# A change to a kernel

A Trainium2 kernel in raw Bass. Each change is traced through the code before it is run; then its result is given, and at the end why.

## The inputs

The reference program's inputs, by name, type and shape:

~~~text
L0_attn_x: float32 [4, 1024, 512]
L0_attn_conv_w: float32 [512, 1, 4]
L0_attn_conv_b: float32 [512]
L0_attn_xproj_w: float32 [160, 512]
L0_attn_dtproj_w: float32 [512, 128]
L0_attn_dtproj_b: float32 [512]
L0_attn_A_log: float32 [512, 16]
L0_attn_D_skip: float32 [512]
L0_ffn_Wg1: float32 [8, 512]
L0_ffn_Wg2: float32 [8, 8]
L0_ffn_Wup: float32 [8, 256, 512]
L0_ffn_bup: float32 [8, 256]
L0_ffn_Wdown: float32 [8, 512, 256]
L0_ffn_bdown: float32 [8, 512]
L0_c: float32 [4, 512]
L0_wmod: float32 [512, 3072]
~~~

## The kernel

This version passes the check below. Parts that the changes do not touch are left out, as marked.

~~~python
import concourse.bass as bass
from concourse import mybir
from contextlib import ExitStack
from collections import Counter
T, D, NS, NC = 4096, 512, 16, 8
CT, FT = 512, 256
NE, NM = 8, 16
NF = 2 * NC
W = 4 * NS
NDA, NDB, NG = 2, 4, 3
NH, NWD = 3, 3
LAG = 6
F0 = 24
EMPTIED = {"rows": ("mod", "mod"), "gbrows": ("gbcp", "gb0"), "tr": ("hm", "hm"),
           "bcp": ("bct", "bct"), "ct": ("ctm", "ctm"), "dtp": ("dtt", "dtt"), "dz": ("m", "m"),
           "ftr": ("fev", "fev"), "r1": ("r12", "tg"), "r2": ("r22", "lg"), "r5": ("r52", "stt"),
           "flip": ("acc", "acc")}
ATTENTION = {
    "ldx": -5, "sta": (7, 9, 11, 13), "nma": 15, "stb": (17, 19, 21, 23), "rsa": 25, "pad": 19, "xn": (27, 29, 29, 31), "tr": (31, 35, 39, 43),
    "hm": (33, 37, 41, 45), "u3": (35, 39, 43, 47), "hc": 47, "ldxp": 47, "lddt": 65, "bcp": 61, "bcq": (63, 67, 69),
    "bct": 71, "bw": 73, "ct": 73, "ctm": 75, "dtp": 71, "dtq": (75, 77, 79), "dtt": 81, "ug": (83, 85, 87, 89),
    "dz": (89, 93, 97, 101), "ab": (91, 95, 99, 103), "m": (91, 95, 99, 103), "ex": (93, 97, 101, 105), "ln": 107,
    "del": (109, 113, 117, 121), "du": (111, 115, 119, 123), "ud": (113, 117, 121, 125)}
TAPS = [(37, 0, 2, None), (41, 0, 1, None), (45, 1, 2, None), (47, 0, 0, 45), (49, 2, 2, None), (51, 1, 1, 49),
        (53, 3, 2, None), (55, 2, 1, 53), (57, 1, 0, None), (59, 3, 1, 57), (61, 2, 0, None), (63, 3, 0, 61)]
ROUTER = {
# ... lines 27 to 35 left out
PAIR = {"sr": -4, "wd": -4, "up": (0, 2), "th": (4, 4), "ys": (4, 4), "t1": (6, 6), "g": (8, 10), "dn": (12, 14),
        "to": (16, 16), "fin": (18, 18), "out": (20, 20), "gbl": 18, "xa": 22}
FAST = {"sr": -4, "wd": -4, "up": (0, 2), "th": (4, 4), "ys": (4, 4), "t1": (4, 4), "g": (6, 8), "dn": (10, 10),
        "to": (16, 16), "fin": (18, 18), "out": (20, 20), "gbl": 18, "xa": 22}
PAIRS = [49 + 8 * p for p in range(16)]
FAST_PAIRS = [49 + 6 * p for p in range(16)]
TAIL_PAIRS = [49 + 8 * p for p in range(16)]
FIRST = ((7, ("gbclamp",)), (17, ("rows", 4)), (19, ("mod", 4)), (21, ("rows", 3)), (23, ("mod", 3)), (25, ("late",)),
         (27, ("bdh",)), (29, ("bdl",)),
         (41, ("xa", 1, 0)), (41, ("xa", 1, 1)), (43, ("xa", 2, 1)), (45, ("gbl", 0)))
SKIP0 = ((2, 6), (3, 8), (0, 14), (1, 18))
SKIP = ((2, 0), (3, 6), (0, 14), (1, 18))
def attention_places(c):
    at = []
    for what, places in ATTENTION.items():
        if what == "ldx" and c < 2:
            continue
        if what == "bcq" or what == "dtq":
            at += [(h, (what, c, kk + 1)) for kk, h in enumerate(places)]
        elif isinstance(places, tuple):
            at += [(h, (what, c, dt)) for dt, h in enumerate(places)]
        else:
            at.append((places, (what, c)))
    for h, dt, tap, scaled in TAPS:
        at += [(h, ("conv", c, dt, tap))] if scaled is None else [(scaled, ("cvs", c, dt, tap)), (h, ("cva", c, dt, tap))]
    return at
def router_places(cs):
    at = []
    for what, places in ROUTER["even" if cs % 2 == 0 else "last" if cs // 2 == NC - 2 else "odd"].items():
        if isinstance(places, tuple):
            at += [(h, (what, cs, i)) for i, h in enumerate(places)]
        else:
            at.append((places, (what, cs)))
    return at
def ffn_places(cs, p):
    c, odd = divmod(cs, 2)
    pair = FAST if c == NC - 2 else PAIR
    b = (FAST_PAIRS if c == NC - 2 else TAIL_PAIRS if c == NC - 1 else PAIRS)[NE * odd + p]
    at = [(b + pair["sr"], ("sr", cs, p)), (b + pair["wd"], ("wd", cs, p))]
    for what in ("up", "th", "ys", "t1", "g"):
        at += [(b + h, (what, cs, 2 * p + i)) for i, h in enumerate(pair[what])]
    for i, h in enumerate(pair["dn"]):
        at += [(b + h, ("dn", cs, 2 * p + i, 0)), (b + h, ("dn", cs, 2 * p + i, 1))]
    if p == NE - 1:
        for what in ("to", "fin", "out"):
            at += [(b + h, (what, cs, j)) for j, h in enumerate(pair[what])]
        if odd and c % 2 and c < NC - 1:
            at.append((b + pair["gbl"], ("gbl", c // 2 + 1)))
        if c + 2 + odd < NC:
            at.append((b + pair["xa"], ("xa", c + 2 + odd, odd)))
    return at
# ... lines 87 to 99 left out
def schedule():
    places = {}
    def place(h, task):
        places.setdefault(h, []).append(task)
    for dt in range(4):
# ... lines 105 to 108 left out
    for h, task in FIRST:
# ... lines 110 to 115 left out
            place(8 * i - 3, ("wu", i))
    for c in range(1, NC):
        for h, task in attention_places(c):
            place(2 * W * (c - 1) + h, task)
    for cs in range(NF):
        for h, task in router_places(cs):
            place(2 * W * (cs // 2 + 1) + h, task)
    for cs in range(NF):
        for p in range(NE):
            for h, task in ffn_places(cs, p):
                place(2 * W * (cs // 2 + 1) + h, task)
    for c in range(0, NC, 2):
        for n in range(NS):
            place(2 * W * c + 8 * n + 11, ("st", c, n))
    turns, sums = {}, {}
    for i in range(W * NC):
        c, n, j = i // W, i // 4 % NS, i % 4
        turns.setdefault(i + LAG, []).append(("flip", c, n, j))
    for c in range(NC):
        for j, h in SKIP if c else SKIP0:
            turns.setdefault(W * c + h // 2, []).append(("flip", c, -1, j))
    for s, flips in turns.items():
        sums[s + 1] = [("acc", *k) for _, *k in flips]
    def unit(i):
        return i // W, i // 4 % NS, i % 4
    order = head()
# ... lines 142 to 155 left out
def adaln_kernel(nc, x, pvec, alog, ct, wmod, xpT, dtT, wg1T, wg2T, wupT, bup, wdT, bdn, out):
    f32, f32r, u32 = mybir.dt.float32, mybir.dt.float32r, mybir.dt.uint32
    ALU, ACT = mybir.AluOpType, mybir.ActivationFunctionType
    EPS = 1e-5
    ctx = ExitStack()
    with ctx:
        def sb(name, shape, dt=f32):
            return ctx.enter_context(nc.sbuf_tensor(name, shape, dt))
        ACC = sb("ACC", [128, 10, D])
        U = sb("U", [128, 4, CT])
        DELP = sb("DELP", [128, 2, 4, CT + 3])
        DEL = DELP[:, :, :, 3:CT + 3]
        DU = sb("DU", [128, 2, 4, CT])
        BR = sb("BR", [128, 2, CT])
        DB = sb("DB", [128, NDB, CT])
        H = sb("H", [128, NH, 4, CT])
        G = sb("G", [128, NG, FT])
        TY = sb("TY", [128, 4 * FT])
        XT = sb("XT", [128, 4 * D])
        XH = XT[:, 0:4 * FT]
        TO = XT[:, 4 * FT:4 * D].rearrange("p (j d) -> p j d", j=2)
        TH = TY[:, 0:2 * FT].rearrange("p (s t) -> p s t", s=2)
        YS = TY[:, 2 * FT:4 * FT].rearrange("p (s t) -> p s t", s=2)
        SR = sb("SR", [128, 2, FT])
        H2H = sb("H2H", [128, 2, 4, FT], f32r)
        H2L = sb("H2L", [128, 2, 4, FT], f32r)
        WUH = sb("WUH", [128, 4, 2048], f32r)
        WUL = sb("WUL", [128, 4, 2048], f32r)
        WD = sb("WD", [128, NWD, 2, D])
        GB = sb("GB", [128, D])
        PV = sb("PV", [128, 4, 7])
        BUP = sb("BUP", [128, NM])
        BUPH = sb("BUPH", [128, NM])
        AN = sb("AN", [128, 4, NS])
        MOD = sb("MOD", [128, 5, 4, 4])
        DGA = sb("DGA", [128, 4, 4])
        WG1 = sb("WG1", [128, 4, NE])
        WG2 = sb("WG2", [NE, NE])
        BDN = sb("BDN", [96, D], f32r)
        ID = sb("ID", [128, 128])
        ONE = sb("ONE", [128, 1])
        MH = sb("MH", [128, 4])
        IO = sb("IO", [128, 104])
        CTM = sb("CTM", [128, 2, 4, NS])
        ST = sb("ST", [128, NS, 4])
        HC = sb("HC", [128, 4, 3])
        ABS, AMV, ARS, ANM = [sb(f"NA{i}", [128, 4, k]) for i, k in enumerate((6, 2, 1, 1))]
        ASM, ANG, ASQ = [sb(f"NB{i}", [128, 4]) for i in range(3)]
        FSM, FNG, FSQ = [sb(f"NG{i}", [128, 2]) for i in range(3)]
        FRS, FNM = [sb(f"NF{i}", [128, 2, 1]) for i in range(2)]
        JUNK = sb("JUNK", [128, 3, D])
        LG = sb("LG", [128, 2, NE])
        MX = sb("MX", [128, 2, NE])
        IX = sb("IX", [128, 2, NE], u32)
        IXF = sb("IXF", [128, 2, NE])
        RS = sb("RS", [128, 4, 2])
        DM, PE1, P1, P2 = [RS[:, i] for i in range(4)]
        S1 = sb("S1", [128, 2, 104])
        S2 = sb("S2", [128, 2, 104])
        SHI = sb("SHI", [128, 2, NE], f32r)
        STT = sb("STT", [104, FT])
        STR = sb("STR", [96, FT], f32r)
        XN2 = XH.rearrange("p (j d) -> p j d", j=2)
        H2F = XH.rearrange("p (j d t) -> p d j t", j=2, d=4)
        HHV, HLV = [[z[:, h].rearrange("p d (j t) -> p d j t", j=2) for h in range(2)] for z in (H2H, H2L)]
        WS = [XH, TY[:]]
        TG, SCT, BDX = STT[0:NE], STT[96:96 + NE], XT[0:96, 4 * FT:4 * FT + D]
        banks = [ctx.enter_context(nc.psum_tensor(f"pb{i}", [128, 512], f32)) for i in range(8)]
        DA, DN = banks[0:2], banks[6:8]
        bscr = nc.dram_tensor("bscr", [NC, NS, CT], f32).ap()
        sscr = nc.dram_tensor("sscr", [2 * NC, NE, FT], f32).ap()
        gscr = nc.dram_tensor("gscr", [4, D], f32).ap()
# ... lines 228 to 231 left out
        CTX = H[:, 1, 3, 0:16].rearrange("p (k b) -> p k b", k=4)
        SC = ST[:, 12:16]
        MT1, MT2 = H[:, 1, 3, 32:48], H[:, 1, 3, 48:64]
        WD0 = WD[:, 0:2].rearrange("p r k d -> p (r k) d")
        WM = [WD0, H[:, 2], XT[:].rearrange("p (k d) -> p k d", k=4), WD0, DEL[:, 1], DU[:, 1]]
# ... lines 237 to 239 left out
        nth, tally = {}, Counter()
        for task in order:
# ... lines 242 to 244 left out
        bank_of, freed = {}, {}
        held, last = {b: None for b in range(2, 8)}, {b: -1 for b in range(2, 8)}
        for task in order:
# ... lines 248 to 253 left out
        S = {}
        for name in ("id0", "id", "one", "mh", "io", "sc0", "sc", "an0", "an", "buph", "modp", "mod",
# ... lines 256 to 264 left out
            S[name] = ctx.enter_context(nc.semaphore(f"s_{name}"))
        def work_bank(eng, task):
            past = freed[task]
            if past is not None:
                sem = next(sem for done, sem in EMPTIED.values() if done == past[0])
                eng.wait_ge(S[sem], nth[past] * (2 if sem in ("fev", "stt") else 1))
            return banks[bank_of[task]]
        def tap_done(eng, c, dt, tap):
            sem = "conv" if ("conv", c, dt, tap) in nth else "cva"
            eng.wait_ge(S[sem], nth[sem, c, dt, tap])
        def up_of(m):
            return banks[5][:, m % 2 * FT:m % 2 * FT + FT]
        def acc_tile(c, j):
            return ACC[:, 2 * (c % 2) + j] if j < 2 else ACC[:, 4 + 2 * (c % 3) + j - 2]
        def shift(g, dt, c):
            return MOD[:, g, dt, c // 2:c // 2 + 1]
        def par(dt, k):
            return PV[:, dt, k:k + 1]
        def xn_of(c):
            return DU[:, c % 2]
        def hm_of(c):
            return DELP[:, c % 2]
        def xp_of(c):
            return xn_of(c)[:, 0:2].rearrange("p k t -> p (k t)")[:, 0:640].rearrange("p (k e) -> p k e", k=4)
        def bct_of(c):
            return xn_of(c)[0:32, 2]
        def dtt_of(c):
            return xn_of(c)[:, 3]
        def slot(c, n, q):
            return (c * NS + n) * 4 + q
        block = ctx.enter_context(nc.Block())
        @block.sync
        def _(eng):
            for task in order:
                what, *k = task
                if what == "begin":
                    eng.dma_start(CTX, ct).then_inc(S["d_ctx"], 16)
                    eng.dma_start(DU[:, 0], x_v[0]).then_inc(S["d_x"], 16)
                    eng.dma_start(PV[:], pvec).then_inc(S["d_pv"], 16)
                    eng.dma_start(WM[1], wm_v[1]).then_inc(S["d_wm1"], 16)
                    eng.dma_start(WM[0], wm_v[0]).then_inc(S["d_wm0"], 16)
                    eng.dma_start(AN[:], alog).then_inc(S["d_alog"], 16)
                    eng.dma_start(WM[2], wm_v[2]).then_inc(S["d_wm2"], 16)
                elif what == "ldb":
# ... lines 309 to 311 left out
                elif what == "ldc":
# ... lines 313 to 319 left out
                    for r in (0, 32, 64):
                        eng.dma_start(BDX[r:r + NE], bdn).then_inc(S["d_bdn"], 16)
                elif what == "ldx":
                    c = k[0]
                    if c == 1:
                        eng.wait_ge(S["gbp"], 1)
                    else:
                        eng.wait_ge(S["dbu"], slot(c - 2, NS - 1, 3) + 1)
                    eng.dma_start(xn_of(c), x_v[c]).then_inc(S["d_x"], 16)
                elif what == "ldxp":
                    eng.wait_ge(S["tr"], nth["tr", k[0], 3])
                    eng.dma_start(xp_of(k[0]), xpT.rearrange("(k p) e -> p k e", p=128)).then_inc(S["d_xp"], 16)
                elif what == "lddt":
# ... lines 333 to 336 left out
                    if c % 2 == 0:
                        eng.wait_ge(S["hc"], c // 2 + 1)
                    eng.dma_start(DEL[:, c % 2, 3], dtT).then_inc(S["d_dtp"], 16)
                elif what == "bw":
                    eng.wait_ge(S["bct"], k[0] + 1)
                    eng.dma_start(bscr[k[0]], bct_of(k[0])[0:16, :]).then_inc(S["d_bw"], 16)
                elif what == "br":
                    c, n = k
                    if n == 0:
                        eng.wait_ge(S["d_bw"], 16 * (c + 1))
                    if c * NS + n >= 2:
                        eng.wait_ge(S["dbu"], slot(c, n - 2, 3) + 1)
                    eng.dma_start(BR[:, n % 2], bscr[c, n:n + 1, :].to_broadcast([128, CT])).then_inc(
                        S[f"d_br{n % 2}"], 16)
                elif what == "xa":
                    c, h = k
                    t = (4 + 2 * (c % 3)) if h else 2 * (c % 2)
                    if (c, h) == (2, 1):
                        eng.wait_ge(S["d_gs"], 16)
                    if c >= 2 + h:
# ... lines 357 to 362 left out
                elif what == "gbl":
# ... lines 364 to 366 left out
                    else:
                        eng.wait_ge(S["to"], 8 * b)
                    eng.dma_start(GB[:], gscr[b:b + 1, :].to_broadcast([128, D])).then_inc(S["d_gb"], 16)
                elif what == "wu":
                    i = k[0]
# ... lines 372 to 409 left out
        def _(eng):
            for task in order:
# ... lines 412 to 474 left out
                elif what == "del" and k[0]:
                    c, dt = k
                    eng.wait_ge(S["m"], nth["m", c, dt])
                    eng.wait_ge(S["ln"], 4 * c + dt + 1)
                    eng.tensor_tensor(DEL[:, c % 2, dt], DEL[:, c % 2, dt], xn_of(c)[:, dt], ALU.add).then_inc(
                        S["del"], 1)
                elif what == "du" and k[0]:
                    c, dt = k
                    eng.wait_ge(S["ug"], nth["ug", c, dt])
                    eng.wait_ge(S["del"], nth["del", c, dt])
                    eng.tensor_tensor(DU[:, c % 2, dt], DEL[:, c % 2, dt], U[:, dt], ALU.mult).then_inc(S["du"], 1)
                elif what == "hl":
                    cs, i = k
# ... lines 488 to 491 left out
                    eng.tensor_tensor(HLV[cs % 2][:, d], H2F[:, d], HHV[cs % 2][:, d].bitcast(f32),
                                      ALU.subtract).then_inc(S["hl"], 1)
                elif what == "wlo":
                    i, half = k
                    kk, h = divmod(i, 2)
                    sl = slice(h * 1024 + half * 512, h * 1024 + half * 512 + 512)
                    eng.wait_ge(S["whi"], i + 1)
                    eng.tensor_tensor(WUL[:, kk, sl], WS[h][:, half * 512:half * 512 + 512], WUH[:, kk, sl].bitcast(f32),
                                      ALU.subtract).then_inc(S["wlo"], 1)
                elif what == "sel1":
                    cs = k[0]
                    if cs == 0:
                        eng.wait_ge(S["io"], 5)
                    else:
                        eng.wait_ge(S["r5"], cs)
                    eng.wait_ge(S["rt"], 9 * cs + 8)
                    for j in range(2):
                        eng.tensor_scalar(S1[:, j], IO[:], IXF[:, j, 0:1], P1[:, j:j + 1], ALU.is_equal,
                                          ALU.mult).then_inc(S["sel"], 1)
                elif what == "sel2":
                    cs = k[0]
                    eng.wait_ge(S["rt"], 9 * cs + 9)
                    for j in range(2):
                        eng.tensor_scalar(S2[:, j], IO[:], IXF[:, j, 1:2], P2[:, j:j + 1], ALU.is_equal,
                                          ALU.mult).then_inc(S["sel"], 1)
                    eng.wait_ge(S["sel"], 7 * cs + 4)
                    eng.tensor_tensor(S1[:], S1[:], S2[:], ALU.add).then_inc(S["sel"], 1)
                    eng.wait_ge(S["sel"], 7 * cs + 5)
                    eng.tensor_copy(SHI[:], S1[:, :, 0:NE]).then_inc(S["sel"], 1)
                    eng.wait_ge(S["sel"], 7 * cs + 6)
                    eng.tensor_tensor(S1[:, :, 32:32 + NE], S1[:, :, 0:NE], SHI[:].bitcast(f32), ALU.subtract).then_inc(
                        S["sel"], 1)
                elif what == "dbu":
                    c, n, q = k
                    i = slot(c, n, q)
                    if n == 0:
                        eng.wait_ge(S["du"], nth["du", c, q])
                    if q == 0:
                        eng.wait_ge(S[f"d_br{n % 2}"], 16 * ((c * NS + n) // 2 + 1))
                    if i >= NDB:
                        eng.wait_ge(S["scan"], i - NDB + 1)
                    eng.tensor_tensor(DB[:, i % NDB], DU[:, c % 2, q], BR[:, n % 2], ALU.mult).then_inc(S["dbu"], 1)
                elif what == "frs":
                    cs = k[0]
                    eng.wait_ge(S["fsq"], 2 * (cs + 1))
                    eng.tensor_scalar(FRS[:, :, 0], FSQ[:], 1.0 / D, EPS, ALU.mult, ALU.add).then_inc(S["frs"], 1)
                    eng.wait_ge(S["frs"], 3 * cs + 1)
                    eng.tensor_tensor(FRS[:, :, 0], FRS[:, :, 0], MH[:, 0:2], ALU.pow).then_inc(S["frs"], 1)
                    eng.wait_ge(S["frs"], 3 * cs + 2)
                    eng.tensor_tensor(FNM[:, :, 0], FNG[:], FRS[:, :, 0], ALU.mult).then_inc(S["frs"], 1)
                elif what == "g":
                    cs, m = k
# ... lines 544 to 546 left out
                    if i >= NG:
                        eng.wait_ge(S["dn1"], i - NG + 1)
                    eng.tensor_tensor(G[:, i % NG], TH[:, m % 2], YS[:, m % 2], ALU.mult).then_inc(S["g"], 1)
                elif what == "fin":
                    cs, j = k
                    acc = acc_tile(cs // 2, 2 * (cs % 2) + j)
                    eng.wait_ge(S["to"], nth["to", cs, j])
                    eng.tensor_tensor(acc, acc, TO[:, j], ALU.add).then_inc(S["fin"], 1)
        @block.scalar
        def _(eng):
            squares = []
            def square_out(eng, sem):
                if len(squares) >= 3:
                    old = squares[-3]
                    eng.wait_ge(S[old], squares[:-2].count(old))
                squares.append(sem)
                return JUNK[:, (len(squares) - 1) % 3]
            for task in order:
                what, *k = task
                if what == "begin":
                    eng.wait_ge(S["d_ctx"], 16)
                    eng.activation(SC, CTX, ACT.Tanh, scale=0.5).then_inc(S["sc0"], 1)
                elif what == "decay":
                    eng.wait_ge(S["d_alog"], 16)
                    eng.activation(AN[:], AN[:], ACT.Exp).then_inc(S["an0"], 1)
                elif what == "gbcp":
                    eng.wait_ge(S["gbp"], 1)
                    eng.activation(GR0, banks[bank_of["gbrows",]][0:4, :], ACT.Copy).then_inc(S["gb0"], 1)
                elif what == "sta" and k[0]:
                    c, j = k
                    if j == 0:
                        eng.wait_ge(S["d_x"], 16 * (c + 1))
                    eng.activation(xn_of(c)[:, j], xn_of(c)[:, j], ACT.Copy, accum_out=ASM[:, j:j + 1]).then_inc(S["asm"], 1)
                elif what == "stb":
                    c, j = k
                    eng.wait_ge(S["ang"], c)
                    eng.activation(square_out(eng, "asq"), xn_of(c)[:, j], ACT.Square, bias=ANG[:, j:j + 1],
                                   accum_out=ASQ[:, j:j + 1]).then_inc(S["asq"], 1)
                elif what == "fst":
                    cs, j = k
                    c, jj = cs // 2, 2 * (cs % 2) + j
                    eng.wait_ge(S["acc"], nth["acc", c, NS - 1, jj])
                    eng.activation(acc_tile(c, jj), acc_tile(c, jj), ACT.Copy, accum_out=FSM[:, j:j + 1]).then_inc(
                        S["fsm"], 1)
                elif what == "fsu":
                    cs, j = k
                    eng.wait_ge(S["fng"], cs + 1)
                    eng.activation(square_out(eng, "fsq"), acc_tile(cs // 2, 2 * (cs % 2) + j), ACT.Square,
# ... lines 595 to 601 left out
                elif what == "hm":
# ... lines 603 to 609 left out
                    eng.activation(hm_of(c)[:, dt, 3:515], banks[bank_of["tr", c, dt]][:], ACT.Identity,
                                   scale=shift(1, dt, c), bias=shift(0, dt, c)).then_inc(S["hm"], 1)
                elif what == "u3":
                    c, dt = k
# ... lines 614 to 652 left out
                elif what == "m" and k[0]:
                    c, dt = k
                    if dt == 0 and c % 2 == 0:
                        eng.wait_ge(S["hc"], c // 2 + 1)
                    eng.activation(DEL[:, c % 2, dt], banks[bank_of["dz", c, dt]][:], ACT.Relu, bias=par(dt, 5)).then_inc(
                        S["m"], 1)
                elif what == "ex":
                    c, dt = k
                    eng.wait_ge(S["ab"], nth["ab", c, dt])
                    eng.activation(xn_of(c)[:, dt], xn_of(c)[:, dt], ACT.Exp, scale=-1.0).then_inc(S["ex"], 1)
                elif what == "ln":
                    c = k[0]
# ... lines 665 to 669 left out
                elif what == "ug":
                    c, dt = k
                    if dt == 0:
                        eng.wait_ge(S["dtp"], c + 1)
                    eng.activation(U[:, dt], U[:, dt], ACT.Copy, scale=shift(2, dt, c)).then_inc(S["ug"], 1)
                elif what == "ud":
                    c, dt = k
                    if c == 0 and dt == 0:
                        eng.wait_ge(S["dga"], 1)
                    eng.wait_ge(S["du"], nth["du", c, dt])
                    eng.activation(U[:, dt], U[:, dt], ACT.Copy, scale=par(dt, 6) if c else DGA[:, dt, 0:1]).then_inc(
                        S["ud"], 1)
                elif what == "da":
                    c, n, q = k
                    i = slot(c, n, q)
                    if i == 0:
                        eng.wait_ge(S["an"], 1)
                    if n == 0:
                        eng.wait_ge(S["del"], nth["del", c, q])
                    if i >= NDA:
                        eng.wait_ge(S["scan"], i - NDA + 1)
                    eng.activation(DA[i % NDA][:], DEL[:, c % 2, q], ACT.Exp, scale=AN[:, q, n:n + 1]).then_inc(
                        S["da"], 1)
                elif what == "st":
                    c, n = k
                    if c == 0 and n == 12:
                        eng.wait_ge(S["modp"], 5)
                    eng.wait_ge(S["scan"], slot(c, n, 3) + 1)
                    eng.activation(ST[:, n], H[:, (c * NS + n) % NH, :, CT - 1], ACT.Copy).then_inc(S["st"], 1)
                elif what == "whi":
                    i = k[0]
                    kk, h = divmod(i, 2)
                    eng.wait_ge(S[f"d_wu{h}"], 16 * (i // 2 + 1))
                    eng.activation(WUH[:, kk, h * 1024:h * 1024 + 1024], WS[h], ACT.Copy).then_inc(S["whi"], 1)
                elif what == "fxn":
                    cs, j = k
# ... lines 706 to 768 left out
        def _(eng):
            def clamp(src, dst, tmp, sem, n0):
                eng.tensor_scalar(tmp, src, 0.0, 2.0, ALU.is_ge, ALU.mult).then_inc(sem, 1)
                eng.wait_ge(sem, n0 + 1)
                eng.tensor_scalar(tmp, tmp, -1.0, None, ALU.add).then_inc(sem, 1)
                eng.wait_ge(sem, n0 + 2)
                eng.tensor_tensor(dst, src, tmp, ALU.mult).then_inc(sem, 1)
                eng.wait_ge(sem, n0 + 3)
                eng.scalar_tensor_tensor(out=dst, in0=dst, scalar=0.25, in1=tmp, op0=ALU.max, op1=ALU.mult).then_inc(
                    sem, 1)
            for task in order:
# ... lines 780 to 823 left out
                elif what == "conv":
# ... lines 825 to 831 left out
                    eng.scalar_tensor_tensor(out=U[:, dt], in0=hm_of(c)[:, dt, tap:tap + 512], scalar=par(dt, tap),
                                             in1=U[:, dt], op0=ALU.mult, op1=ALU.add).then_inc(S["conv"], 1)
                elif what == "m" and k[0] == 0:
                    c, dt = k
# ... lines 836 to 840 left out
                elif what == "del" and k[0] == 0:
                    c, dt = k
                    eng.wait_ge(S["m"], dt + 1)
                    eng.wait_ge(S["ln"], dt + 1)
                    eng.tensor_tensor(DEL[:, 0, dt], DEL[:, 0, dt], xn_of(c)[:, dt], ALU.add).then_inc(S["del"], 1)
                elif what == "du" and k[0] == 0:
                    c, dt = k
                    eng.wait_ge(S["del"], nth["del", c, dt])
                    eng.scalar_tensor_tensor(out=DU[:, c % 2, dt], in0=DEL[:, c % 2, dt], scalar=shift(2, dt, c),
                                             in1=U[:, dt], op0=ALU.mult, op1=ALU.mult).then_inc(S["du"], 1)
                elif what == "scan":
                    c, n, q = k
                    i = slot(c, n, q)
                    if q == 0 and c % 2 and n < NH:
                        eng.wait_ge(S["st"], nth["st", c - 1, NS - NH + n])
                    if q == 0 and c % 2 == 0 and n >= NH:
                        eng.wait_ge(S["st"], nth["st", c, n - NH])
                    if q == 0 and c * NS + n >= NH:
                        pc, pn = divmod(c * NS + n - NH, NS)
                        eng.wait_ge(S["flip"], nth["flip", pc, pn, 3])
                    eng.wait_ge(S["dbu"], i + 1)
                    eng.wait_ge(S["da"], i + 1)
                    eng.tensor_tensor_scan(H[:, (c * NS + n) % NH, q], DA[i % NDA][:], DB[:, i % NDB],
                                           ST[:, n, q:q + 1] if c % 2 else 0.0, ALU.mult, ALU.add).then_inc(
                        S["scan"], 1)
                elif what == "acc":
                    c, n, j = k
                    acc = acc_tile(c, j)
                    if n == 0 and j == 0:
                        eng.wait_ge(S["ctm"], c + 1)
                        eng.wait_ge(S["d_xa0"], 16 * (c + 1))
                    if n < 0 and j == 2:
                        eng.wait_ge(S["d_xa1"], 16 * (c + 1))
                    if nth[task] > 2:
                        eng.wait_ge(S["acc"], nth[task] - 2)
                    eng.wait_ge(S["flip"], nth["flip", c, n, j])
                    eng.scalar_tensor_tensor(out=acc, in0=banks[bank_of["flip", c, n, j]][:],
                                             scalar=1.0 if n < 0 else CTM[:, c % 2, j, n:n + 1], in1=acc, op0=ALU.mult,
                                             op1=ALU.add).then_inc(S["acc"], 1)
                elif what == "r22":
                    cs = k[0]
                    eng.wait_ge(S["g2"], cs + 1)
                    eng.tensor_copy(LG[:].rearrange("p j e -> p (j e)"), banks[bank_of["r2", cs]][:, 0:16]).then_inc(
                        S["lg"], 1)
                elif what == "r3":
                    cs = k[0]
                    eng.wait_ge(S["lg"], cs + 1)
                    for j in range(2):
                        eng.max(MX[:, j], LG[:, j]).then_inc(S["rt"], 1)
                elif what == "r31":
                    cs = k[0]
                    eng.wait_ge(S["rt"], 9 * cs + 2)
                    eng.tensor_tensor(DM, MX[:, :, 1], MX[:, :, 0], ALU.subtract).then_inc(S["rt"], 1)
                    for j in range(2):
                        eng.max_index(IX[:, j], MX[:, j], LG[:, j]).then_inc(S["rt"], 1)
                elif what == "r4":
                    cs = k[0]
                    eng.wait_ge(S["rt"], 9 * cs + 5)
                    eng.tensor_copy(IXF[:], IX[:]).then_inc(S["rt"], 1)
                elif what == "r40":
                    cs = k[0]
                    eng.wait_ge(S["e1"], cs + 1)
                    eng.tensor_scalar(P1, PE1, 1.0, None, ALU.add).then_inc(S["rt"], 1)
                elif what == "r41":
                    eng.wait_ge(S["rt"], 9 * k[0] + 7)
                    eng.reciprocal(P1, P1).then_inc(S["rt"], 1)
                elif what == "r42":
                    cs = k[0]
                    eng.wait_ge(S["rt"], 9 * cs + 8)
                    eng.tensor_tensor(P2, PE1, P1, ALU.mult).then_inc(S["rt"], 1)
                elif what == "ys":
                    cs, m = k
                    i = cs * NM + m
                    if m % 2 == 0:
                        eng.wait_ge(S[f"d_sr{m // 2 % 2}"], 16 * (i // 4 + 1))
                    eng.wait_ge(S["th"], i // 2 * 2 + 2)
                    eng.scalar_tensor_tensor(out=YS[:, m % 2], in0=up_of(m),
                                             scalar=BUP[:, m:m + 1], in1=SR[:, m // 2 % 2], op0=ALU.add,
                                             op1=ALU.mult).then_inc(S["ys"], 1)
                elif what == "to":
                    cs, j = k
# ... lines 922 to 926 left out
                    eng.wait_ge(S[f"dn{j}"], NM * (cs + 1))
                    eng.tensor_tensor(TO[:, j], DN[j][:], GB[:], ALU.mult).then_inc(S["to"], 1)
        @block.tensor
        def _(eng):
            for task in order:
# ... lines 932 to 989 left out
                        eng.wait_ge(S["d_dtp"], 16 * (c + 1))
                        eng.wait_ge(S["dtt"], c + 1)
                    b = work_bank(eng, task)
                    eng.matmul(b[:], DEL[:, c % 2, 3][:, dt * 128:dt * 128 + 128], dtt_of(c), start=True,
                               stop=True).then_inc(S["dz"], 1)
                elif what == "flip":
                    c, n, j = k
                    if n < 0 and j == 2:
                        eng.wait_ge(S["ud"], 4 * (c + 1))
                    if n >= 0 and j == 0:
                        eng.wait_ge(S["scan"], slot(c, n, 3) + 1)
                    b = work_bank(eng, task)
                    src = U if n < 0 else H[:, (c * NS + n) % NH]
                    for dt in range(4):
                        t = eng.transpose(b[:, dt * 128:dt * 128 + 128], src[:, dt, j * 128:j * 128 + 128], ID[:])
                    t.then_inc(S["flip"], 1)
                elif what == "ftr":
                    cs, h = k
                    b = work_bank(eng, task)
                    for d in range(2):
                        for j in range(2):
# ... lines 1011 to 1074 left out
def kernel(L0_attn_x, L0_attn_conv_w, L0_attn_conv_b, L0_attn_xproj_w, L0_attn_dtproj_w, L0_attn_dtproj_b,
# ... lines 1076 to 1080 left out
    def col(a):
        return np.asarray(a).reshape(4, 128, -1).transpose(1, 0, 2)
# ... lines 1083 to 1101 left out
    for name, a in ins.items():
        a = np.ascontiguousarray(a)
        arrays[f"in_{name}"] = a
        args.append(nc.dram_tensor(f"in_{name}", a.shape, mybir.dt.from_np(a.dtype), kind="ExternalInput").ap())
    args.append(nc.dram_tensor("out_0", (T, D), mybir.dt.float32, kind="ExternalOutput").ap())
# ... lines 1107 to 1110 left out
~~~

## The check

Each version is built for the chip and then run in the instruction-level simulator with its race detector on. The run must end, and the outputs must be finite and agree with the reference within bounds. A version can fail by a data race, a semaphore race, a deadlock, NaN or inf, wrong values, a read of memory that it has not written, or a refusal by the build. The simulator fills memory that was never written with NaN and refuses most reads of bytes that still belong to an earlier tile. The race detector takes semaphore waits and drains, with what follows from them, as order. Queue order serves between TensorE's matmuls and transposes, except in the row-tile case below; on another engine it does not order a compute instruction's write after an earlier compute instruction's read, whatever the distance. It also counts as data races, when nothing orders them, two engines on one PSUM bank and 32-partition quadrant, reads included; two matmuls from different row tiles of one tiling mode into one bank and quadrant; and two Pool instructions in which different Q7 cores both read or both write the same 16 partitions, the cores being counted from each operand's start partition. A wait on an engine's compute instruction covers its earlier compute instructions. Most reads of SBUF or PSUM bytes last written under another tensor's name are refused, padding included.

## Change 1, to the kernel above

~~~diff
--- before.py
+++ after.py
@@ -9,6 +9,7 @@
 W = 4 * NS
 NDA, NDB, NG = 2, 4, 3
 NH, NWD = 3, 3
+SPLIT = {NC - 1}
 LAG = 6
 F0 = 24
 EMPTIED = {"rows": ("mod", "mod"), "gbrows": ("gbcp", "gb0"), "tr": ("hm", "hm"),
@@ -44,7 +45,16 @@
          (27, ("bdh",)), (29, ("bdl",)),
          (41, ("xa", 1, 0)), (41, ("xa", 1, 1)), (43, ("xa", 2, 1)), (45, ("gbl", 0)))
 SKIP0 = ((2, 6), (3, 8), (0, 14), (1, 18))
-SKIP = ((2, 0), (3, 6), (0, 14), (1, 18))
+SKIP = ((2, 0), (3, 6), (0, 14), (1, 14))
+def part(c, g, r):
+    if c in SPLIT:
+        h, k = divmod(g, NS // 2)
+        return 2 * k + r // 2, h, (2 * (r % 2), 2 * (r % 2) + 1), 2 * k + r // 2, 2 * h + r % 2
+    return g, None, (r,), g, r
+def state_from(c, h):
+    return c % 2 == 1 or h == 1
+def state_kept(c, g):
+    return c % 2 == 0 or (c in SPLIT and g < NS // 2)
 def attention_places(c):
     at = []
     for what, places in ATTENTION.items():
@@ -119,14 +129,15 @@
             place(2 * W * (c - 1) + h, task)
     for cs in range(NF):
         for h, task in router_places(cs):
-            place(2 * W * (cs // 2 + 1) + h, task)
+            place(2 * W * (cs // 2 + 1) - (W if cs % 2 == 0 and cs // 2 in SPLIT else 0) + h, task)
     for cs in range(NF):
         for p in range(NE):
             for h, task in ffn_places(cs, p):
                 place(2 * W * (cs // 2 + 1) + h, task)
-    for c in range(0, NC, 2):
-        for n in range(NS):
-            place(2 * W * c + 8 * n + 11, ("st", c, n))
+    for c in range(NC):
+        for g in range(NS):
+            if state_kept(c, g):
+                place(2 * W * c + 8 * g + 11, ("st", c, g))
     turns, sums = {}, {}
     for i in range(W * NC):
         c, n, j = i // W, i // 4 % NS, i % 4
@@ -292,7 +303,34 @@
             return xn_of(c)[:, 3]
         def slot(c, n, q):
             return (c * NS + n) * 4 + q
+        def last_sum(c, j):
+            return (NS // 2 * (j // 2 + 1) - 1, 2 + j % 2) if c in SPLIT else (NS - 1, j)
+        def rows_of_b(c, g):
+            return sum(32 if cc in SPLIT else 16 for cc in range(c + 1) for gg in range(g % 2, NS, 2)
+                       if (cc, gg) <= (c, g))
         block = ctx.enter_context(nc.Block())
+        def select(eng, what, cs):
+            if what == "sel1":
+                if cs == 0:
+                    eng.wait_ge(S["io"], 5)
+                else:
+                    eng.wait_ge(S["r5"], cs)
+                eng.wait_ge(S["rt"], 9 * cs + 8)
+                for j in range(2):
+                    eng.tensor_scalar(S1[:, j], IO[:], IXF[:, j, 0:1], P1[:, j:j + 1], ALU.is_equal,
+                                      ALU.mult).then_inc(S["sel"], 1)
+            else:
+                eng.wait_ge(S["rt"], 9 * cs + 9)
+                for j in range(2):
+                    eng.tensor_scalar(S2[:, j], IO[:], IXF[:, j, 1:2], P2[:, j:j + 1], ALU.is_equal,
+                                      ALU.mult).then_inc(S["sel"], 1)
+                eng.wait_ge(S["sel"], 7 * cs + 4)
+                eng.tensor_tensor(S1[:], S1[:], S2[:], ALU.add).then_inc(S["sel"], 1)
+                eng.wait_ge(S["sel"], 7 * cs + 5)
+                eng.tensor_copy(SHI[:], S1[:, :, 0:NE]).then_inc(S["sel"], 1)
+                eng.wait_ge(S["sel"], 7 * cs + 6)
+                eng.tensor_tensor(S1[:, :, 32:32 + NE], S1[:, :, 0:NE], SHI[:].bitcast(f32), ALU.subtract).then_inc(
+                    S["sel"], 1)
         @block.sync
         def _(eng):
             for task in order:
@@ -346,8 +384,15 @@
                         eng.wait_ge(S["d_bw"], 16 * (c + 1))
                     if c * NS + n >= 2:
                         eng.wait_ge(S["dbu"], slot(c, n - 2, 3) + 1)
-                    eng.dma_start(BR[:, n % 2], bscr[c, n:n + 1, :].to_broadcast([128, CT])).then_inc(
-                        S[f"d_br{n % 2}"], 16)
+                    if c in SPLIT:
+                        for r in (0, 2):
+                            st, h, _, _, _ = part(c, n, r)
+                            eng.dma_start(BR[:, n % 2, r // 2 * FT:r // 2 * FT + FT],
+                                          bscr[c, st:st + 1, h * FT:h * FT + FT].to_broadcast([128, FT])).then_inc(
+                                S[f"d_br{n % 2}"], 16)
+                    else:
+                        eng.dma_start(BR[:, n % 2], bscr[c, n:n + 1, :].to_broadcast([128, CT])).then_inc(
+                            S[f"d_br{n % 2}"], 16)
                 elif what == "xa":
                     c, h = k
                     t = (4 + 2 * (c % 3)) if h else 2 * (c % 2)
@@ -498,39 +543,25 @@
                     eng.wait_ge(S["whi"], i + 1)
                     eng.tensor_tensor(WUL[:, kk, sl], WS[h][:, half * 512:half * 512 + 512], WUH[:, kk, sl].bitcast(f32),
                                       ALU.subtract).then_inc(S["wlo"], 1)
-                elif what == "sel1":
-                    cs = k[0]
-                    if cs == 0:
-                        eng.wait_ge(S["io"], 5)
-                    else:
-                        eng.wait_ge(S["r5"], cs)
-                    eng.wait_ge(S["rt"], 9 * cs + 8)
-                    for j in range(2):
-                        eng.tensor_scalar(S1[:, j], IO[:], IXF[:, j, 0:1], P1[:, j:j + 1], ALU.is_equal,
-                                          ALU.mult).then_inc(S["sel"], 1)
-                elif what == "sel2":
-                    cs = k[0]
-                    eng.wait_ge(S["rt"], 9 * cs + 9)
-                    for j in range(2):
-                        eng.tensor_scalar(S2[:, j], IO[:], IXF[:, j, 1:2], P2[:, j:j + 1], ALU.is_equal,
-                                          ALU.mult).then_inc(S["sel"], 1)
-                    eng.wait_ge(S["sel"], 7 * cs + 4)
-                    eng.tensor_tensor(S1[:], S1[:], S2[:], ALU.add).then_inc(S["sel"], 1)
-                    eng.wait_ge(S["sel"], 7 * cs + 5)
-                    eng.tensor_copy(SHI[:], S1[:, :, 0:NE]).then_inc(S["sel"], 1)
-                    eng.wait_ge(S["sel"], 7 * cs + 6)
-                    eng.tensor_tensor(S1[:, :, 32:32 + NE], S1[:, :, 0:NE], SHI[:].bitcast(f32), ALU.subtract).then_inc(
-                        S["sel"], 1)
+                elif what in ("sel1", "sel2") and k[0] < NF - 2:
+                    select(eng, what, k[0])
                 elif what == "dbu":
-                    c, n, q = k
-                    i = slot(c, n, q)
+                    c, n, r = k
+                    i = slot(c, n, r)
+                    _, h, qs, _, _ = part(c, n, r)
                     if n == 0:
-                        eng.wait_ge(S["du"], nth["du", c, q])
-                    if q == 0:
-                        eng.wait_ge(S[f"d_br{n % 2}"], 16 * ((c * NS + n) // 2 + 1))
+                        eng.wait_ge(S["du"], nth["du", c, qs[-1]])
+                    if r == 0:
+                        eng.wait_ge(S[f"d_br{n % 2}"], rows_of_b(c, n))
                     if i >= NDB:
                         eng.wait_ge(S["scan"], i - NDB + 1)
-                    eng.tensor_tensor(DB[:, i % NDB], DU[:, c % 2, q], BR[:, n % 2], ALU.mult).then_inc(S["dbu"], 1)
+                    if h is None:
+                        eng.tensor_tensor(DB[:, i % NDB], DU[:, c % 2, r], BR[:, n % 2], ALU.mult).then_inc(S["dbu"], 1)
+                    else:
+                        b = BR[:, n % 2, r // 2 * FT:r // 2 * FT + FT]
+                        eng.tensor_tensor(DB[:, i % NDB].rearrange("p (k t) -> p k t", k=2),
+                                          DU[:, c % 2, qs[0]:qs[0] + 2, h * FT:h * FT + FT],
+                                          b.unsqueeze(1).to_broadcast([128, 2, FT]), ALU.mult).then_inc(S["dbu"], 1)
                 elif what == "frs":
                     cs = k[0]
                     eng.wait_ge(S["fsq"], 2 * (cs + 1))
@@ -585,7 +616,7 @@
                 elif what == "fst":
                     cs, j = k
                     c, jj = cs // 2, 2 * (cs % 2) + j
-                    eng.wait_ge(S["acc"], nth["acc", c, NS - 1, jj])
+                    eng.wait_ge(S["acc"], nth[("acc", c, *last_sum(c, jj))])
                     eng.activation(acc_tile(c, jj), acc_tile(c, jj), ACT.Copy, accum_out=FSM[:, j:j + 1]).then_inc(
                         S["fsm"], 1)
                 elif what == "fsu":
@@ -680,22 +711,34 @@
                     eng.activation(U[:, dt], U[:, dt], ACT.Copy, scale=par(dt, 6) if c else DGA[:, dt, 0:1]).then_inc(
                         S["ud"], 1)
                 elif what == "da":
-                    c, n, q = k
-                    i = slot(c, n, q)
+                    c, n, r = k
+                    i = slot(c, n, r)
+                    st, h, qs, _, _ = part(c, n, r)
                     if i == 0:
                         eng.wait_ge(S["an"], 1)
                     if n == 0:
-                        eng.wait_ge(S["del"], nth["del", c, q])
+                        eng.wait_ge(S["del"], nth["del", c, qs[-1]])
                     if i >= NDA:
                         eng.wait_ge(S["scan"], i - NDA + 1)
-                    eng.activation(DA[i % NDA][:], DEL[:, c % 2, q], ACT.Exp, scale=AN[:, q, n:n + 1]).then_inc(
-                        S["da"], 1)
+                    if h is None:
+                        eng.activation(DA[i % NDA][:], DEL[:, c % 2, r], ACT.Exp, scale=AN[:, r, n:n + 1]).then_inc(
+                            S["da"], 1)
+                    else:
+                        eng.activation(DA[i % NDA][:, 0:FT], DEL[:, c % 2, qs[0], h * FT:h * FT + FT], ACT.Exp,
+                                       scale=AN[:, qs[0], st:st + 1])
+                        eng.activation(DA[i % NDA][:, FT:CT], DEL[:, c % 2, qs[1], h * FT:h * FT + FT], ACT.Exp,
+                                       scale=AN[:, qs[1], st:st + 1]).then_inc(S["da"], 1)
                 elif what == "st":
                     c, n = k
                     if c == 0 and n == 12:
                         eng.wait_ge(S["modp"], 5)
                     eng.wait_ge(S["scan"], slot(c, n, 3) + 1)
-                    eng.activation(ST[:, n], H[:, (c * NS + n) % NH, :, CT - 1], ACT.Copy).then_inc(S["st"], 1)
+                    if c in SPLIT:
+                        eng.activation(ST[:, 2 * n:2 * n + 2].rearrange("p n q -> p q n"),
+                                       H[:, (c * NS + n) % NH].rearrange("p q (n t) -> p q n t", n=2)[:, :, :, FT - 1],
+                                       ACT.Copy).then_inc(S["st"], 1)
+                    else:
+                        eng.activation(ST[:, n], H[:, (c * NS + n) % NH, :, CT - 1], ACT.Copy).then_inc(S["st"], 1)
                 elif what == "whi":
                     i = k[0]
                     kk, h = divmod(i, 2)
@@ -849,33 +892,44 @@
                     eng.scalar_tensor_tensor(out=DU[:, c % 2, dt], in0=DEL[:, c % 2, dt], scalar=shift(2, dt, c),
                                              in1=U[:, dt], op0=ALU.mult, op1=ALU.mult).then_inc(S["du"], 1)
                 elif what == "scan":
-                    c, n, q = k
-                    i = slot(c, n, q)
-                    if q == 0 and c % 2 and n < NH:
-                        eng.wait_ge(S["st"], nth["st", c - 1, NS - NH + n])
-                    if q == 0 and c % 2 == 0 and n >= NH:
-                        eng.wait_ge(S["st"], nth["st", c, n - NH])
-                    if q == 0 and c * NS + n >= NH:
+                    c, n, r = k
+                    i = slot(c, n, r)
+                    st, h, qs, _, _ = part(c, n, r)
+                    if r == 0 and c * NS + n >= NH:
                         pc, pn = divmod(c * NS + n - NH, NS)
                         eng.wait_ge(S["flip"], nth["flip", pc, pn, 3])
+                        if state_kept(pc, pn):
+                            eng.wait_ge(S["st"], nth["st", pc, pn])
+                    if r == 0 and h == 1:
+                        eng.wait_ge(S["st"], nth["st", c, n - NS // 2])
                     eng.wait_ge(S["dbu"], i + 1)
                     eng.wait_ge(S["da"], i + 1)
-                    eng.tensor_tensor_scan(H[:, (c * NS + n) % NH, q], DA[i % NDA][:], DB[:, i % NDB],
-                                           ST[:, n, q:q + 1] if c % 2 else 0.0, ALU.mult, ALU.add).then_inc(
-                        S["scan"], 1)
+                    if h is None:
+                        eng.tensor_tensor_scan(H[:, (c * NS + n) % NH, r], DA[i % NDA][:], DB[:, i % NDB],
+                                               ST[:, n, r:r + 1] if state_from(c, h) else 0.0, ALU.mult,
+                                               ALU.add).then_inc(S["scan"], 1)
+                    else:
+                        for x, q in enumerate(qs):
+                            t = eng.tensor_tensor_scan(H[:, (c * NS + n) % NH, q, r // 2 * FT:r // 2 * FT + FT],
+                                                       DA[i % NDA][:, x * FT:x * FT + FT],
+                                                       DB[:, i % NDB, x * FT:x * FT + FT],
+                                                       ST[:, st, q:q + 1] if state_from(c, h) else 0.0, ALU.mult,
+                                                       ALU.add)
+                        t.then_inc(S["scan"], 1)
                 elif what == "acc":
-                    c, n, j = k
+                    c, n, r = k
+                    _, _, _, st, j = part(c, n, r) if n >= 0 else (0, 0, 0, 0, r)
                     acc = acc_tile(c, j)
-                    if n == 0 and j == 0:
+                    if n == 0 and r == 0:
                         eng.wait_ge(S["ctm"], c + 1)
                         eng.wait_ge(S["d_xa0"], 16 * (c + 1))
                     if n < 0 and j == 2:
                         eng.wait_ge(S["d_xa1"], 16 * (c + 1))
                     if nth[task] > 2:
                         eng.wait_ge(S["acc"], nth[task] - 2)
-                    eng.wait_ge(S["flip"], nth["flip", c, n, j])
-                    eng.scalar_tensor_tensor(out=acc, in0=banks[bank_of["flip", c, n, j]][:],
-                                             scalar=1.0 if n < 0 else CTM[:, c % 2, j, n:n + 1], in1=acc, op0=ALU.mult,
+                    eng.wait_ge(S["flip"], nth["flip", c, n, r])
+                    eng.scalar_tensor_tensor(out=acc, in0=banks[bank_of["flip", c, n, r]][:],
+                                             scalar=1.0 if n < 0 else CTM[:, c % 2, j, st:st + 1], in1=acc, op0=ALU.mult,
                                              op1=ALU.add).then_inc(S["acc"], 1)
                 elif what == "r22":
                     cs = k[0]
@@ -908,6 +962,8 @@
                     cs = k[0]
                     eng.wait_ge(S["rt"], 9 * cs + 8)
                     eng.tensor_tensor(P2, PE1, P1, ALU.mult).then_inc(S["rt"], 1)
+                elif what in ("sel1", "sel2") and k[0] >= NF - 2:
+                    select(eng, what, k[0])
                 elif what == "ys":
                     cs, m = k
                     i = cs * NM + m
@@ -993,15 +1049,15 @@
                     eng.matmul(b[:], DEL[:, c % 2, 3][:, dt * 128:dt * 128 + 128], dtt_of(c), start=True,
                                stop=True).then_inc(S["dz"], 1)
                 elif what == "flip":
-                    c, n, j = k
-                    if n < 0 and j == 2:
+                    c, n, r = k
+                    if n < 0 and r == 2:
                         eng.wait_ge(S["ud"], 4 * (c + 1))
-                    if n >= 0 and j == 0:
+                    if n >= 0 and r == 0:
                         eng.wait_ge(S["scan"], slot(c, n, 3) + 1)
                     b = work_bank(eng, task)
                     src = U if n < 0 else H[:, (c * NS + n) % NH]
                     for dt in range(4):
-                        t = eng.transpose(b[:, dt * 128:dt * 128 + 128], src[:, dt, j * 128:j * 128 + 128], ID[:])
+                        t = eng.transpose(b[:, dt * 128:dt * 128 + 128], src[:, dt, r * 128:r * 128 + 128], ID[:])
                     t.then_inc(S["flip"], 1)
                 elif what == "ftr":
                     cs, h = k
~~~

### Trace

1. The hunks, in order.
 - Constants: `SPLIT = {7}`. `SKIP` moves skip tile 1 from h 18 to h 14. `part`, `state_from` and `state_kept` are new.
 - Schedule: router tasks of sub-chunk 14 move W = 64 half-steps earlier. `st` is placed for even c and for c = 7, g < 8.
 - Helpers: `last_sum`, `rows_of_b`, `select`.
 - Sync: `br` of chunk 7 becomes two DMAs into halves of `BR[:, n % 2]`, 32 on `d_br`.
 - First compute block: `sel1`/`sel2` kept only for cs < 14; `dbu` gets a broadcast form for chunk 7.
 - Scalar: `fst` wait through `last_sum`; `da` as two activations; `st` writes two states.
 - Block with the scans: `scan` waits rewritten and scans split; `acc` remapped; `select` for cs 14 and 15.
 - Tensor: `flip` renamed to r.

2. Does the mapping agree between writer and reader? For c = 7, g = 0: r = 0 gives state 0, h 0, qs (0,1), and r = 2 gives state 1, qs (0,1). The scan writes `H[..., q, r // 2 * FT : +FT]`, so columns 0-255 are state 2k and 256-511 are state 2k+1. Flip r takes columns 128r. So r = 0,1 are state 2k, tiles 2h, 2h+1, and r = 2,3 are state 2k+1, the same tiles. `part` returns state 2k + r//2 and j = 2h + r%2. For g = 15, r = 3 this is state 15, tile 3. All 16 states reach all four tiles once.

3. Is B complete when `dbu` reads it? `rows_of_b(6, 15)`: seven chunks × 8 groups × 16 = 896, equal to the old 16 × 56. `rows_of_b(7, 0)` = 896 + 32 = 928, the sum of both DMAs of g = 0. g = 2 gives 960. The `br` of g = 2 is issued only after `dbu` ≥ `slot(7, 0, 3) + 1`, which came after the 928 wait. No later DMA can therefore fill the count, which is the danger the Trainium skill describes under "Why a DMA increments its semaphore by 16 and not by 1". The second half of `bscr` was written by the same `bw`, already waited for.

4. `dbu` operands: output `[128,2,256]` view of DB, `DU[:, 1, qs, h*256:+256]`, and `b` broadcast over 2. All lie in SBUF, which the Pool engine needs. At g = 0, r = 0 waits `du` of dt 1 and r = 1 waits dt 3; r = 2,3 follow. DB reuse waits `scan` ≥ i − 3. The scan counts only on the second of its two instructions, so both reads of DB have ended.

5. `da`: the first activation has no increment, the second counts. ScalarE is a strict FIFO and a wait on its instruction covers earlier ones. `del` waits use qs[-1]: 1, then 3. DA bank i%2 is rewritten only at `scan` ≥ i − 1, after both reads of slot i − 2. No PSUM bank is shared by a running write and read.

6. Did removing the two `st` waits in `scan` lose anything? Old: odd c, n < 3 waited st (c−1, 13+n); even c, n ≥ 3 waited st (c, n−3). New: pc, pn is three groups back, and `state_kept(pc, pn)` covers even pc in both cases. For (7,3) it waits st (7,0); for (7,10), st (7,7); for (7,11), none was made. Each H slot is thus protected from `st`.

7. Does ST hold the right data? Scan (7,0) reads ST 0 and 1 from chunk 6, having waited st (6,13). By g = 2 it has waited st (6,15), and g = 7 reads ST 14,15. `st` (7,0) waits `scan` ≥ `slot(7,0,3)+1`, then writes ST 0:2 from columns 255 and 511, both sides [128,4,2]. Scan (7,8) waits st (7,0) and reads ST 0 and 1; scan (7,15) waits st (7,7) and reads 14,15. Read, overwrite and read are all ordered.

8. `acc` waits only `nth − 2`. Can two successive sums touch one tile at distance 1? For c = 7 the turns are T6: tile 0; T7: tile 1, skip 0, skip 1; T8: tile 0; T9: tile 1. The order 0,1,0,1,0,1 has distance exactly 2, and `acc` ≥ nth − 2 covers it. With the old turn 9 for skip 1, T7's skip 0 would be followed by T8's tile 0; the move to 14 removes that. At g = 8 tiles 2,3 alternate likewise. Chunks 1 to 6: 0,1,0,1,2,3,0 also holds. Chunk 0 keeps `SKIP0`: T9 gives 3, skip 1; T10 0; T11 1, distance 2.

9. `last_sum(7, j)`: j 0 → (7,2), j 1 → (7,3), j 2 → (15,2), j 3 → (15,3). `part` maps these back to tiles 0,1,2,3, each the last sum into its tile. Other c give (15, j). `fst` rewrites ACC only afterwards.

10. Do three flips in turn 7 still find banks? With the FFN on 5, 6 and 7, banks 2, 3 and 4 remain. Flip (c,0,0) holds one until its `acc` in turn 7. If that sum precedes the flips in the list, three banks serve. The allocator and the interleaving (lines 142-155, 242-244, 248-253) are left out; the printed lines do not settle it.

11. `select` on the block with the scans, cs = 14: it waits `r5` ≥ 14 and `rt` ≥ 134. If r5(13) waits for the Pool engine's 98th `sel`, increments from the two engines never mix; that wait is left out. Within the call: 98 → 100 (sel1) → 102, and `7*14+4` = 102 is met; 103 and 104 follow, ending at 105. For cs = 15 `r5` ≥ 15 orders the S1 and S2 rewrites after 105. `IO` was waited for by the Pool engine before. The `rt` waits are met by the same engine's r41 and r42, so these must stand earlier in `order`. The `ROUTER` offsets are left out.

12. The router of 14 moved by 64. Its first sums finish at turn 38 of chunk 7, h 76, as before turn 70, h 140: the same lead of 64. FFN 12 ends its `up` at h 49 + 42 + 2 = 93, FFN 13 begins at 97. Whether 14's H2H, XH and STR writes come after the readers of 12 and 13 depends on the waits before these writes, which are left out. `H2H[:, 0]` is cs%2 = 0, so the reader that matters there is 12.

13. Names: `for x, q in enumerate(qs)` makes `x` local only in that block function, where no printed line uses the argument `x`. `nth[("acc", c, *last_sum(...))]` is a four-field key that exists. No new buffer, so SBUF does not grow.

14. Weighing: every printed wait, count and index closes. The riskiest new access is chunk 7's accumulation into alternating tiles, closed by `eng.wait_ge(S["acc"], nth[task] - 2)` with the `SKIP` move. ST reuse is next, closed by `S["st"], nth["st", c, n - NS // 2]`. What stays open is bank supply in turn 7 and the router order. The forecast is a pass.

Verdict before the run: it passes the check (chance of passing: 75 in 100).

### Result

The version passed the check.

## Why change 1 passed

A near version failed with a data race:

~~~text
RaceCondition: Single-core race (core 0)
READ(ACC) without proper synchronization with prior op WRITE(ACC) which is DVE instruction #1373, but this READ is only synchronized with DVE instructions through #1372.
Prior Instruction I-12086 : DVE TensorScalarPtr wait:S[s_flip]>=481 out=[dt.float32@ACC_set+1024:[[5120, 128], [1, 512]]] in=[dt.float32@pb3_set:[[512, 128], [1, 512]], 1, dt.float32@ACC_set+1024:[[5120, 128], [1, 512]]] op0=AluOpType.mult reverse0=False op1=AluOpType.add reverse1=False apply_transpose=False is_tensor_scalar_addr=False is_scalar_tensor_tensor=True is_tensor_tensor_scan=False negate_second_output=False  update:S[s_acc]++1
[cut]
~~~

From that version to this one:

~~~diff
--- before.py
+++ after.py
@@ -46,5 +46,5 @@
          (41, ("xa", 1, 0)), (41, ("xa", 1, 1)), (43, ("xa", 2, 1)), (45, ("gbl", 0)))
 SKIP0 = ((2, 6), (3, 8), (0, 14), (1, 18))
-SKIP = ((2, 0), (3, 6), (0, 14), (1, 18))
+SKIP = ((2, 0), (3, 6), (0, 14), (1, 14))
 def part(c, g, r):
     if c in SPLIT:
~~~

The tightest place is the order of chunk 7's sums into `ACC`. Each sum reads and rewrites its tile, but waits only `eng.wait_ge(S["acc"], nth[task] - 2)`, so two neighbouring sums must not share a tile. `part` now sends r = 0, 1, 2, 3 of group 0 to tiles 0, 1, 0, 1. With `(0, 14), (1, 14)` both skip sums belong to turn 7, and the order is 0, 1, skip 0, skip 1, 0, 1: equal tiles are exactly two apart.

The near version had `(1, 18)`, so skip 1 came in turn 9. Skip 0 was then directly followed by the sum of r = 2, again tile 0. The message fits. `ACC_set+1024` with a row of 5120 is tile 2, which is `acc_tile(7, 0)`, and the scalar 1 marks a skip sum. `s_flip` >= 481 is 7 × 68 = 476 plus skip 2, skip 3, r 0, r 1 and skip 0. The reader, likely the sum of r = 2, is covered only through DVE #1372, one short of #1373. Before the split, r = 2 went to tile 2, so skip 0 had no such neighbour. The rule is in the code's wait; the message confirms it.

On a chip. No chip run of this version is shown, and a pass in the simulator leaves that open.

The trace in hindsight. The forecast was right. Step 8 decided it, and named the near version's fault: "T7's skip 0 would be followed by T8's tile 0". Step 12 is false in "as before turn 70, h 140: the same lead of 64": tile 1's last sum came from i = 61, flip turn 67, sum turn 68, h 136. With the finish now at h 76, the sums end 60 half-steps earlier while the router moved by 64, so the router's distance behind them shrank by 4. Steps 10, 11 and 12 rested partly on left-out lines (bank allocation, the wait in r5, `ROUTER`, the waits before 14's writes). The pass settles those doubts for this checker: three flips in turn 7 find banks, and the moved selection and router meet no race or deadlock there. The passing version has no second fault that the run shows.

To carry over. When a change remaps which accumulator tile a sum goes to and each sum waits only for the one two before it, list the sums across the turn boundaries, skip sums included, and check that no two neighbours share a tile.
